# A change to a kernel

A Trainium2 kernel in raw Bass. Each change is traced through the code before it is run; then its result is given, and at the end why.

## The inputs

The reference program's inputs, by name, type and shape:

~~~text
x: float32 [6250, 128]
src: int32 [100000]
dst: int32 [100000]
edge_attr_128: float32 [100000, 128]
edge_type_8: int32 [100000]
L0_gnn_W: float32 [128, 128]
L0_gnn_b: float32 [128]
L0_gnn_We: float32 [128, 128]
L0_gnn_be: float32 [128]
L1_gnn_q_w: float32 [128, 128]
L1_gnn_q_b: float32 [128]
L1_gnn_k_w: float32 [128, 128]
L1_gnn_v_w: float32 [128, 128]
L1_gnn_out_w: float32 [128, 128]
L1_gnn_out_b: float32 [128]
L1_gnn_g1: float32 [128]
L1_gnn_b1: float32 [128]
L1_gnn_lin1_w: float32 [512, 128]
L1_gnn_lin1_b: float32 [512]
L1_gnn_lin2_w: float32 [128, 512]
L1_gnn_lin2_b: float32 [128]
L1_gnn_g2: float32 [128]
L1_gnn_b2: float32 [128]
L2_gnn_W1: float32 [8, 128, 256]
L2_gnn_root1: float32 [128, 256]
L2_gnn_b1: float32 [256]
L2_gnn_W2: float32 [8, 256, 128]
L2_gnn_root2: float32 [256, 128]
L2_gnn_b2: float32 [128]
L3_gnn_Wq: float32 [128, 128]
L3_gnn_bq: float32 [128]
L3_gnn_Wk: float32 [128, 128]
L3_gnn_bk: float32 [128]
L3_gnn_Wv: float32 [128, 128]
L3_gnn_bv: float32 [128]
L3_gnn_Wskip: float32 [128, 128]
L3_gnn_bskip: float32 [128]
L3_gnn_Wgate: float32 [256, 128]
L3_gnn_Wfuse: float32 [128, 128]
~~~

## The kernel

This version passes the check below. Parts that the changes do not touch are left out, as marked.

~~~python
from contextlib import ExitStack
import concourse.bass as bass
from concourse import mybir
P = 128
D = 128
N = 6250
E = 100000
NW = 50
NP = NW * P
REST = N - (N // P) * P
LASTW = N // P
T = 832
TB = 7
TA = TB * P
EP, EC = 125, E // 125
RELS = 8
# ... lines 17 to 19 left out
HID = 256
FF = 512
# ... lines 22 to 37 left out
class Semaphores:
    def __init__(self, nc):
        self.nc, self.out = nc, []
    def __call__(self, name):
        self.out.append(self.nc.alloc_semaphore(name=name))
# ... lines 43 to 71 left out
    def sb(self, name, shape, dt=F32):
        return self.ctx.enter_context(self.nc.sbuf_tensor(f"{self.name}_{name}", shape, dt))
    def ps(self, name, shape=(P, 512), dt=F32):
        return self.ctx.enter_context(self.nc.psum_tensor(f"{self.name}_{name}", list(shape), dt))
def survey(nc, g, sem, a):
# ... lines 77 to 79 left out
    with Stage(nc, "sv") as st:
# ... lines 81 to 84 left out
        digit, junk = st.sb("digit", [EP, EC], BF16), st.sb("junk", [EP, EC], BF16)
# ... lines 86 to 94 left out
        spare, order = st.sb("spare", [P, NW]), st.sb("order", [P, 1])
# ... lines 96 to 100 left out
        pf, ps = st.ps("pf"), st.ps("ps")
# ... lines 102 to 107 left out
        with nc.Block() as block:
            @block.sync
            def _(sp):
# ... lines 111 to 123 left out
                sp.dma_start(g.edges_d[:, E:E + P].unsqueeze(0), padi[:, :, :]).then_inc(copied, 16)
# ... lines 125 to 257 left out
def tables(nc, g, sem, a, early, scratch):
    W = 16
    GR = EC // W
    B8 = TB + 1
    K = NW // 5
# ... lines 263 to 268 left out
    g.acc0 = early.sb("acc0", [P, NW * (2 * D + RELS)])
    with Stage(nc, "tb") as st:
        raw = st.sb("raw", [P, B8, 3, P], I32)
        rawf = st.sb("rawf", [P, B8, 3, P])
        ok = st.sb("ok", [P, B8, P])
        keys = st.sb("keys", [P, TB, P])
        pads = st.sb("pads", [1, P])
        local = st.sb("local", [P, TB, P], BF16)
        less, var, rstd, shift = (st.sb(k, [P, NW]) for k in ("less", "var", "rstd", "shift"))
# ... lines 278 to 290 stand in the diff
        slot, turn_of = {}, {}
        for k in range(K):
            mine = [j for j in range(k) if (j in BY_ACT) == (k in BY_ACT)]
            slot[k], turn_of[k] = (0 if k in BY_ACT else 2) + len(mine) % 2, len(mine) // 2
        with nc.Block() as block:
            @block.sync
            def _(sp):
# ... lines 298 to 304 left out
                sp.dma_start(g.rows[:, :], g.rows_d).then_inc(out, 16)
                sp.wait_ge(out, 64)
                sp.wait_ge(keyed, 1)
                for b in range(TB):
                    n = min(P, T - b * P)
                    sp.dma_start(view(g.keys_d.tensor, P + b * P * P, [[P, n], [1, P]]), keys[0:n, b, :]).then_inc(kept, 16)
                    sp.dma_start(view(g.local_d.tensor, b * P * P, [[P, n], [1, P]]), local[0:n, b, :]).then_inc(kept, 16)
                sp.dma_start(view(g.keys_d.tensor, 0, [[P, 1], [1, P]]), pads[:, :]).then_inc(kept, 16)
                sp.dma_start(view(g.keys_d.tensor, P + T * P, [[P, 1], [1, P]]), pads[:, :]).then_inc(kept, 16)
                sp.wait_ge(kept, 16 * (2 * TB + 2))
                for b in range(TB):
                    n = min(P, T - b * P)
# ... lines 317 to 328 stand in the diff
            def _(pool):
                for k in (1, 0, 2):
                    for b in range(B8):
                        pool.indirect_dma_start(raw[:, b, k, :], None, g.edges_d.rearrange("k (e one) -> (k e) one", one=1),
                                                bass.IndirectOffsetOnAxis(g.starti[:, b:b + 1], 0),
# ... lines 334 to 337 left out
            def _(act):
                act.wait_ge(evened, 1)
                for v in range(NW):
                    if v >= 4:
                        act.wait_ge(squared, v - 3)
                    nc.scalar.activation(junk[:, v % 4, :], g.x[:, v * D:(v + 1) * D], ACT.Square, bias=less[:, v:v + 1],
# ... lines 344 to 350 left out
                for b in range(B8):
                    bank = pt[b % 2]
                    act.wait_ge(turned, b + 1)
                    if b == TB - 1:
                        nc.scalar.copy(g.late_src[:, :], bank[:, 0:P])
                        nc.scalar.copy(g.late[:, :, :].rearrange("p k e -> p (k e)"), bank[:, P:3 * P]).then_inc(taken, 1)
                    else:
                        bs = slice(min(b, TB - 1) * P, (min(b, TB - 1) + 1) * P)
                        nc.scalar.copy(g.src_i[:, bs], bank[:, 0:P])
                        nc.scalar.copy(g.dloc[:, bs], bank[:, P:2 * P])
                        nc.scalar.copy(g.rel[:, bs], bank[:, 2 * P:3 * P]).then_inc(taken, 1)
# ... lines 362 to 373 stand in the diff
                    pe.wait_ge(built, 2 * (i + 1))
                    for k in range(W):
                        mm = nc.tensor.matmul(ps[:, 0:NW], low[:, i % 2, :, k], high[:, i % 2, :, k],
                                              start=(i == 0 and k == 0), stop=(i == GR - 1 and k == W - 1))
                    mm.then_inc(counted, 1)
                    if LAY < i <= LAY + B8:
                        b = i - LAY - 1
                        if b == 0:
                            pe.wait_ge(laid, 1)
                        if b >= 2:
                            pe.wait_ge(taken, b - 1)
                        for k in range(3):
                            t = nc.tensor.transpose(pt[b % 2][:, k * P:(k + 1) * P], rawf[:, b, k, :], g.ident[:, :])
                        t.then_inc(turned, 1)
            @block.vector
            def _(dve):
# ... lines 390 to 392 left out
                nc.vector.tensor_copy(lows[:, :, :], g.iota[0:EP, :].unsqueeze(2).broadcast_to([EP, P, W]))
                c.step(nc.vector.tensor_copy(highs[:, :, :], g.iota[0:EP, 0:NW].unsqueeze(2).broadcast_to([EP, NW, W])))
# ... lines 395 to 398 left out
                for i in range(GR):
# ... lines 400 to 409 left out
                    if i == LAY:
# ... lines 411 to 423 left out
                        nc.vector.tensor_copy(local[:, :, :], rawf[:, 0:TB, 1, :]).then_inc(keyed, 1)
# ... lines 425 to 427 left out
                        nc.vector.tensor_copy(rawf[:, :, 2, :], raw[:, :, 2, :]).then_inc(laid, 1)
# ... lines 429 to 432 left out
                dve.wait_ge(counted, GR)
                nc.vector.tensor_scalar(nsrc[:, :], ps[:, 0:NW], 1.0, None, ALU.max).then_inc(asked, 1)
                dve.wait_ge(answered, 1)
                dve.wait_ge(scaled, 1)
                c.step(nc.vector.reciprocal(nsrc[:, :], nsrc[:, :]))
# ... lines 438 to 450 stand in the diff
    nc.vector.memset(key[T - (TB - 1) * P:, TB - 1, :], -1.0)
    c.step(nc.vector.tensor_scalar(edgei[:, :], g.tile_i[:, 0:1], S - 1, None, ALU.bitwise_and))
    c.step(nc.vector.tensor_copy(edge[:, :], edgei[:, :]))
    c.step(nc.vector.tensor_scalar(edge[:, :], edge[:, :], 0.0, FAR, ALU.is_equal, ALU.mult))
    dve.wait_ge(g.keys_in, 16 * TB)
    c.step(nc.vector.tensor_tensor(mask[:, :, 0, :], key[:, :, 1:P + 1], key[:, :, 0:P], ALU.not_equal))
    c.step(nc.vector.tensor_tensor(mask[:, :, 1, :], key[:, :, 1:P + 1], key[:, :, 2:P + 2], ALU.not_equal))
    c.step(nc.vector.tensor_scalar(mask[:, :, 0:2, :], mask[:, :, 0:2, :], FAR, None, ALU.mult))
    for b in range(TB):
        nc.vector.tensor_tensor_scan(mask[:, b, 2, :], mask[:, b, 0, :], least[:, :], 0.0, ALU.add, ALU.max)
        c.step(nc.vector.tensor_tensor_scan(mask[:, b, 3, ::-1], mask[:, b, 1, ::-1], least[:, :], 0.0,
                                            ALU.add, ALU.max))
    nc.vector.tensor_copy(ends[:, 0, :].unsqueeze(2), mask[:, :, 2, P - 1:P])
    nc.vector.tensor_copy(ends[:, 1, :].unsqueeze(2), mask[:, :, 3, 0:1])
    nc.vector.tensor_tensor(mask[:, :, 0, 0:1], mask[:, :, 0, 0:1],
                            edge[:, :].unsqueeze(1).broadcast_to([P, TB, 1]), ALU.min).then_inc(g.masked, 1)
def store_masks(g, act):
# ... lines 468 to 471 left out
    for b in range(TB):
        n = min(P, T - b * P)
        act.dma_start(view(g.mask_d.tensor, b * P * HS * 4 * P, [[HS * 4 * P, n], [4 * P, HS], [1, 4 * P]]),
                      g.mask[0:n, b, :, :].rearrange("p k e -> p (k e)").unsqueeze(1)
                      .broadcast_to([n, HS, 4 * P])).then_inc(g.masks_out, 16)
def sort_edges(nc, g, sem, src, dst, etype, attr):
    LO, HI = P, NW
    S = 4
    with Stage(nc, "so") as st:
# ... lines 481 to 483 left out
        digit, mask, run, pos, ones = (st.sb(k, [EP, EC]) for k in ("digit", "mask", "run", "pos", "ones"))
        posi = st.sb("posi", [EP, EC], I32)
        count, total, base = (st.sb(k, [EP, P]) for k in ("count", "total", "base"))
        before = st.sb("before", [EP, EP])
        pay_s, idx_s = st.sb("pay_s", [EP, S, 4], I32), st.sb("idx_s", [EP, S], I32)
        frow = st.sb("frow", [EP, S, D])
        ps, pb = st.ps("ps"), st.ps("pb")
# ... lines 491 to 494 left out
        kept = [sem(f"so_kept{s}") for s in range(S)]
        with nc.Block() as block:
            @block.sync
            def _(sp):
                with sp.If(sp.value_load(g.unsorted[0:1, 0:1], min_val=0, max_val=E) > 0):
# ... lines 500 to 509 left out
                    with sp.Fori(0, EC // S) as i:
                        for s in range(S):
                            sp.wait_ge(fetched[s], 16 * (i + 1))
                            sp.dma_start(view(g.attr_d.tensor, (i * S + s) * D, [[EC * D, EP], [1, D]]),
                                         frow[:, s, :]).then_inc(kept[s], 16)
                    for s in range(S):
                        sp.wait_ge(kept[s], 16 * (EC // S))
            @block.vector
            def _(dve):
                with dve.If(dve.value_load(g.unsorted[0:1, 0:1], min_val=0, max_val=E) > 0):
# ... lines 520 to 564 left out
                    nc.vector.tensor_copy(posi[:, :].unsqueeze(2), pay[:, :, 3:4]).then_inc(numbered, 1)
# ... lines 566 to 574 left out
            def _(pool):
                with pool.If(pool.value_load(g.unsorted[0:1, 0:1], min_val=0, max_val=E) > 0):
                    nc.gpsimd.iota(pay[:, :, 3:4], [[1, EC], [0, 1]], base=0, channel_multiplier=EC).then_inc(staged, 1)
                    def stage(i, s):
                        nc.gpsimd.tensor_copy(idx_s[:, s:s + 1], posi[:, bass.ds(i * S + s, 1)]).then_inc(staged, 1)
# ... lines 580 to 597 left out
                    with pool.Fori(0, EC // S) as i:
# ... lines 599 to 605 left out
                        for s in range(S):
                            pool.wait_ge(kept[s], 16 * (i + 1))
                            pool.nop(nofuse=True)
class Nodes:
    EACH = 5
    def __init__(self, nc, g, sem, st, name, weights, biases, transposed, scale, queries):
# ... lines 612 to 616 left out
        self.junk, self.ht, self.vk = st.sb("junk", [P, D]), st.sb("ht", [P, D]), st.sb("vk", [P, 2 * D])
        self.pairs = st.sb("pairs", [P, 2, self.EACH, 2, D])
        self.pt, self.po = st.ps("pt"), st.ps("po")
        (self.ld, self.ready, self.squared, self.rooted, self.scaled, self.normed, self.turned, self.moved, self.projected,
         self.biased, self.queried, self.stored, self.kept, self.joined, self.dv) = (
            sem(f"{name}_{k}") for k in ("ld", "ready", "squared", "rooted", "scaled", "normed", "turned", "moved",
# ... lines 623 to 650 left out
    def keep(self, sp, k):
        first = k - self.EACH + 1
        sp.wait_ge(self.joined, k + 1)
        sp.dma_start(self.g.late_d[:, first * 2 * D:(k + 1) * 2 * D],
                     self.pairs[:, k // self.EACH % 2, :, :, :].rearrange("p w k f -> p (w k f)")).then_inc(self.kept, 16)
    def store(self, sp, k):
        v = self.window(mybir.EngineType.SP, k)
        sp.wait_ge(self.biased, k + 1)
        sp.dma_start(self.g.pair_d[bass.ds(v * P, P), :], self.vk[:, :]).then_inc(self.stored, 16)
    def land(self, sp):
        sp.wait_ge(self.kept, 16 * (NW // self.EACH))
# ... lines 662 to 683 left out
    def join(self, dve, k):
        v = self.window(mybir.EngineType.DVE, k)
        dve.wait_ge(self.normed, k + 1)
        if k >= 2 * self.EACH:
            dve.wait_ge(self.kept, 16 * (k // self.EACH - 1))
        self.nc.vector.tensor_tensor(self.both_of(k), self.x_of(v), self.h_of(k), ALU.add).then_inc(self.joined, 1)
    def norm(self, act, k):
        v = self.window(mybir.EngineType.Activation, k)
        act.wait_ge(self.scaled, 2 * k + 2)
        if k >= 2 * self.EACH:
            act.wait_ge(self.kept, 16 * (k // self.EACH - 1))
# ... lines 695 to 697 left out
    def turn(self, pe, k):
# ... lines 699 to 701 left out
        self.nc.tensor.transpose(self.pt[:, 0:D], self.h_of(k), self.g.ident[:, :]).then_inc(self.turned, 1)
    def move(self, act, k):
        act.wait_ge(self.turned, k + 1)
        if k >= 1:
            act.wait_ge(self.projected, k)
        self.nc.scalar.copy(self.ht[:, :], self.pt[:, 0:D]).then_inc(self.moved, 1)
# ... lines 708 to 723 left out
def gather_nodes(nc, g, sem, name, table, index, coef, weights, biases, scale, queries):
    R = 32
    G = 4
    B = 6
    V = 4
    with Stage(nc, name) as st:
        rows = st.sb("rows", [P, R, D])
        sel = st.sb("sel", [P, V, G, P])
        ps = [st.ps(f"ps{b}") for b in range(B)]
        nodes = Nodes(nc, g, sem, st, name, weights, biases, False, scale, queries)
        gathered = [sem(f"{name}_g{r}") for r in range(R // G)]
        sel_made, summed, added = sem(name + "_sel"), sem(name + "_summed"), sem(name + "_added")
        with nc.Block() as block:
            @block.gpsimd
            def _(pool):
                for t in range(MOST):
                    n = t // G
                    if t >= R and t % G == 0:
                        pool.wait_ge(summed, t - R + G)
                    pool.indirect_dma_start(rows[:, t % R, :], None, table, bass.IndirectOffsetOnAxis(index[:, t:t + 1], 0)) \
                        .then_inc(gathered[n % (R // G)], 16)
# ... lines 745 to 763 left out
            def _(pe):
                pe.wait_ge(nodes.ready, 1)
                for t in range(T):
                    n, i, r = t // G, t // S, t % S
                    if t % G == 0:
                        pe.wait_ge(sel_made, n + 1)
                        if t < MOST:
                            pe.wait_ge(gathered[n % (R // G)], 16 * (G * (n // (R // G)) + min(G, MOST - t)))
                    if t % 2 == 0 and t >= B:
                        pe.wait_ge(added, t - B + 2)
                    nc.tensor.matmul(ps[t % B][:, 0:D], sel[:, n % V, t % G, :], rows[:, t % R, :],
                                     start=True, stop=True).then_inc(summed, 1)
# ... lines 776 to 783 left out
            def _(dve):
                windows = []
                def make_sel(n):
                    if n >= V:
                        dve.wait_ge(summed, G * (n - V + 1))
# ... lines 789 to 793 left out
                def add(t):
# ... lines 795 to 797 left out
                    if t % 2 == 0:
                        dve.wait_ge(summed, t + 2)
                    if t >= 1:
                        dve.wait_ge(added, t)
                    nc.vector.tensor_tensor(x, x, ps[t % B][:, 0:D], ALU.add).then_inc(added, 1)
# ... lines 803 to 821 left out
def gather_first(nc, g, sem, a, queries, own):
    R = 16
    G = 4
    B = 4
    H = 8
    N1 = T // R
    W0 = 2 * D + RELS
    WARM = 6
# ... lines 830 to 840 stand in the diff
                                      st.sb("has", [P, 1]))
        ndst, eps = st.sb("ndst", [P, 1]), st.sb("eps", [P, 1])
        zz = st.sb("z", [P, 4, D])
# ... lines 844 to 851 stand in the diff
        loaded = [sem(f"l0e_a{r}") for r in range(R)]
        (chosen, widened, summed, added, ld, dv, turned_w, ready, degreed, degreed_step, rooted0, scaled0, mixed, biased0, turned0, moved0,
         multiplied0, x_done, squared, rooted, scaled, normed, turned, moved, projected, queried, halved, multiplied,
         scored, x_kept, ht_kept, stored) = (
            sem("l0e_" + k) for k in (
                "chosen", "widened", "summed", "added", "ld", "dv", "turnw", "ready", "degreed", "dstep", "root0", "scaled0", "mixed", "biased0",
                "turned0", "moved0", "mult0", "x_done", "squared", "rooted", "scaled", "normed", "turned", "moved",
                "projected", "queried", "vk", "multiplied", "scored", "x_kept", "ht_kept", "stored"))
        def here(k):
            return 0 <= k < NW
        def reach(eng, one, value):
            if value > 0:
                eng.wait_ge(one, value)
        def cols(v, n=D):
            return bass.ds(v * n, n)
        with nc.Block() as block:
            @block.gpsimd
            def _(pool):
# ... lines 870 to 876 stand in the diff
                def keep_x(k):
                    if here(k):
                        v = window_of(nc, g, SP_, k)
                        sp.wait_ge(x_done, k + 1)
                        sp.dma_start(g.stash_d[:, cols(v)], g.x[:, cols(v)]).then_inc(x_kept, 16)
                def keep_turned(k):
                    if here(k):
                        v = window_of(nc, g, SP_, k)
                        sp.wait_ge(moved, k + 1)
                        sp.dma_start(g.stash_d[:, bass.ds(v * D + NP, D)], ht[:, :]).then_inc(ht_kept, 16)
                def store(k):
                    if here(k):
                        v = window_of(nc, g, SP_, k)
                        sp.wait_ge(halved, k + 1)
                        sp.dma_start(g.pair_d[bass.ds(v * P, P), :], vk[:, :]).then_inc(stored, 16)
                def steps(features):
                    def rows_of(i):
                        first = windows_of(nc, g, SP_, R * i, R, 0, E - P)
# ... lines 895 to 901 stand in the diff
                                keep_x(i - 5)
                    for i in range(WARM):
                        rows_of(i)
                    for i in range(WARM, N1):
                        rows_of(i)
# ... lines 907 to 925 left out
            def _(act):
                def widen(n, b):
                    act.wait_ge(chosen, n + 1)
                    reach(act, summed, G * (n - 1))
                    nc.scalar.copy(sel[:, b, :, :], narrow[:, b, :, :].rearrange("p n t -> p t n")).then_inc(widened, 1)
# ... lines 931 to 943 left out
                def move_sums(k):
                    act.wait_ge(turned0, k + 1)
                    reach(act, multiplied0, k)
                    nc.scalar.copy(zt[:, :, :].rearrange("p k f -> p (k f)"), pzt[:, 0:2 * D]).then_inc(moved0, 1)
# ... lines 948 to 968 left out
                def move(k):
                    act.wait_ge(turned, k + 1)
                    reach(act, projected, k)
                    reach(act, ht_kept, 16 * k)
                    nc.scalar.copy(ht[:, :], ph[:, 0:D]).then_inc(moved, 1)
# ... lines 974 to 1004 left out
            @block.tensor
            def _(pe):
                def tile(i, r):
                    if r % G == 0:
                        pe.wait_ge(widened, 4 * i + r // G + 1)
# ... lines 1010 to 1017 stand in the diff
                    pe.wait_ge(scaled0, 2 * k + 2)
                    reach(pe, moved0, k)
                    nc.tensor.transpose(pzt[:, 0:D], z[:, 0, :], g.ident[:, :])
                    nc.tensor.transpose(pzt[:, D:2 * D], z[:, 1, :], g.ident[:, :]).then_inc(turned0, 1)
                def multiply_sums(k):
                    pe.wait_ge(moved0, k + 1)
                    reach(pe, x_done, k)
                    nc.tensor.matmul(pz[:, 0:D], zt[:, 0, :], w0[:, 0, :], start=True, stop=False)
                    nc.tensor.matmul(pz[:, 0:D], zt[:, 1, :], w0[:, 1, :], start=False, stop=True).then_inc(multiplied0, 1)
                def turn(k):
                    pe.wait_ge(normed, k + 1)
                    reach(pe, moved, k)
                    nc.tensor.transpose(ph[:, 0:D], hc[:, :], g.ident[:, :]).then_inc(turned, 1)
                def project(k):
                    pe.wait_ge(moved, k + 1)
                    reach(pe, queried, k)
                    reach(pe, halved, k)
                    nc.tensor.matmul(pv[:, 0:3 * D], ht[:, :], w1[:, :], start=True, stop=True).then_inc(projected, 1)
                def steps(i, tiles=True):
                    for r in range(R):
# ... lines 1038 to 1063 left out
            def _(dve):
                c = Chain(dve, dv)
                def add(t, s, w):
                    dve.wait_ge(summed, t + 1)
                    reach(dve, added, t)
                    one = acc[:, bass.ds(w * W0, W0)]
# ... lines 1070 to 1079 stand in the diff
                held = {}
                def look_ahead(t0):
                    held["ws"] = windows_of(nc, g, DVE_, t0)
                def group(t0):
                    ws = held["ws"]
                    for s in range(G):
                        add(t0 + s, s, ws[s])
                def count(k, v):
                    reach(dve, scaled0, 2 * k)
                    reach(dve, rooted0, k)
                    base = 5 * k
                    nc.vector.tensor_reduce(deg[:, :], acc[:, bass.ds(v * W0 + 2 * D, RELS)], X, ALU.add).then_inc(degreed_step, 1)
# ... lines 1092 to 1118 left out
                def leave(k, v):
# ... lines 1120 to 1123 left out
                    nc.vector.tensor_copy(vk[:, :], pv[:, 0:2 * D]).then_inc(halved, 1)
                    dve.wait_ge(queried, k + 1)
                    dve.wait_ge(halved, k + 1)
                    nc.vector.tensor_tensor(prod[:, :], q, vk[:, D:], ALU.mult).then_inc(multiplied, 1)
# ... lines 1128 to 1185 left out
def after_first(nc, g, sem):
    W0 = 2 * D + RELS
# ... lines 1188 to 1209 left out
class Outputs:
# ... lines 1211 to 1215 left out
    def __init__(self, nc, g, sem, st, a, out, acc):
# ... lines 1217 to 1220 left out
        self.z, self.ht, self.xt = st.sb("o_z", [P, D]), st.sb("o_ht", [P, D]), st.sb("o_xt", [P, D])
# ... lines 1222 to 1224 left out
        (self.ld, self.halved, self.clamped, self.capped, self.shared, self.evened, self.turned, self.moved, self.mixed,
         self.biased, self.gated, self.acted, self.apart, self.weighed, self.done) = (
            sem(f"l3o_{k}") for k in ("ld", "halved", "clamped", "capped", "shared", "evened", "turned", "moved", "mixed",
# ... lines 1228 to 1250 left out
    def fetch(self, sp, j):
# ... lines 1252 to 1258 left out
        for i in range(2):
            at = self.window_rank(sp, i)
            sp.dma_start(self.pairs[j % 2][:, i, :, :].rearrange("p k f -> p (k f)"),
                         self.g.late_d[:, bass.ds(at * 2 * D, 2 * D)]).then_inc(self.landed[j % 2], 16)
# ... lines 1263 to 1267 left out
    def store(self, sp, k):
        if k == 0:
            sp.wait_ge(self.clamped, 1)
        if k < NW:
            v = windows_of(self.nc, self.g, mybir.EngineType.SP, k + P // 2, count=1, at=2 * TA, top=LASTW - 1)[0]
            sp.wait_ge(self.done, k + 1)
            sp.dma_start(self.out[bass.ds(v * P, P), :], self.res[:, k % 2, :]).then_inc(self.sent[k % 2], 16)
# ... lines 1275 to 1279 left out
        rows = min(P, N - v * P)
        sp.wait_ge(self.done, k + 1)
        sp.dma_start(self.out[v * P:v * P + rows, :], self.res[0:rows, k % 2, :]).then_inc(self.sent[k % 2], 16)
# ... lines 1283 to 1299 left out
    def move(self, act, k):
        act.wait_ge(self.turned, k + 1)
        if k >= 1:
            act.wait_ge(self.gated, k)
        self.nc.scalar.copy(self.ht[:, :], self.po[:, 0:D]).then_inc(self.moved, 1)
# ... lines 1305 to 1313 left out
    def turn(self, pe, k):
# ... lines 1315 to 1317 left out
        self.nc.tensor.transpose(self.po[:, 0:D], self.h_of(k), self.g.ident[:, :]).then_inc(self.turned, 1)
# ... lines 1319 to 1323 left out
    def gate(self, pe, k):
# ... lines 1325 to 1327 left out
        self.nc.tensor.matmul(self.po[:, 0:D], self.ht[:, :], self.wg[:, :], start=False, stop=True).then_inc(self.gated, 1)
# ... lines 1329 to 1345 left out
    def take_apart(self, dve, k):
        dve.wait_ge(self.acted, k + 1)
        self.nc.vector.tensor_tensor(self.diff[:, 0, :], self.gates[:, 1, :], self.h_of(k),
                                     ALU.subtract).then_inc(self.apart, 1)
# ... lines 1350 to 1362 left out
def attention_edges(nc, g, sem, name, heads, queries, first, acc, aw, outputs=None):
    HD = D // heads
    G = 4
    GS = S // G
    R = 48
    RG = R // G
    V = 4
# ... lines 1370 to 1374 left out
    with Stage(nc, name) as st:
        o = outputs(st) if late else None
        rows = g.xh[:, 0:R * 2 * D].rearrange("p (r f) -> p r f", f=2 * D)
# ... lines 1378 to 1380 left out
        sel = st.sb("sel", [P, V, G, P])
        narrow = st.sb("narrow", [P, 2, P, G], BF16)
        numbers, dloc16 = st.sb("numbers", [P, P, G], BF16), st.sb("dloc16", [P, T], BF16)
        ve = st.sb("ve", [P, V, G, aw])
        prod = st.sb("prod", [P, 2, G, D])
        mask = st.sb("mask", [P, 2, 4, P], BF16)
# ... lines 1387 to 1406 left out
        ps = [st.ps(f"ps{b}") for b in range(NB)]
# ... lines 1408 to 1419 left out
        def slot(t):
# ... lines 1421 to 1894 left out
def layer1(nc, g, sem, a, queries, own):
    H = 8
    AW = D + 2 * H
    K = FF // P
    G = 4
# ... lines 1900 to 1904 left out
    with Stage(nc, "l1") as st:
        with Stage(nc, "l1acc") as sacc:
# ... lines 1907 to 1911 left out
            with Stage(nc, "l1d") as sd:
# ... lines 1913 to 1948 left out
                with nc.Block() as block:
# ... lines 1950 to 2005 left out
                    def _(pe):
# ... lines 2007 to 2043 left out
                        def narrow(i):
# ... lines 2045 to 2152 left out
def messages(nc, g, sem, spare, w, rest, yt, yc, norm, ps):
    W = 4
    K = -(-NW // W)
    x3 = g.x[:, :].rearrange("p (w f) -> p w f", f=D)
    msg = spare.rearrange("p (b f) -> p b f", b=2)
    ht = rest[:, 0:2 * D].rearrange("p (b f) -> p b f", b=2)
    junk = rest[:, 2 * D:(2 + W) * D].rearrange("p (b f) -> p b f", b=W)
    total, less, var, rstd, shift = (rest[:, (2 + W) * D + k * NW:(2 + W) * D + (k + 1) * NW] for k in range(5))
    pt, pm, pz = ps[0:2], ps[2:6], ps[6:8]
    (dv, laid, back, left, meaned, squared, evened, rooted, scaled, normed, turned, moved, mult, tk_a, tk_d) = (
        sem("l2a_" + k) for k in ("dv", "laid", "back", "left", "meaned", "squared", "evened", "rooted", "scaled", "normed",
                                  "turned", "moved", "mult", "tka", "tkd"))
# ... lines 2165 to 2167 left out
    with nc.Block() as block:
# ... lines 2169 to 2177 left out
        def _(act):
# ... lines 2179 to 2214 left out
            for v in range(NW):
# ... lines 2216 to 2220 left out
                for b in range(2):
                    act.wait_ge(mult, 4 * v + b + 1)
                    nc.scalar.copy(msg[:, v % 2, b * 512:(b + 1) * 512], pm[b][:, :]).then_inc(tk_a, 1)
# ... lines 2224 to 2232 left out
        def _(pe):
            def turn_back(k):
                lo, hi = of_group(k)
                pe.wait_ge(laid, k + 1)
                if k >= 2:
                    pe.wait_ge(left, k - 1)
# ... lines 2239 to 2241 left out
            def turn(v):
# ... lines 2243 to 2245 left out
                nc.tensor.transpose(pt[v % 2][:, 0:D], g.h[:, v * D:(v + 1) * D], g.ident[:, :]).then_inc(turned, 1)
# ... lines 2247 to 2262 left out
        def _(dve):
            c = Chain(dve, dv)
            def leave(k):
                lo, hi = of_group(k)
                dve.wait_ge(back, k + 1)
                nc.vector.tensor_tensor(g.x[:, lo * D:hi * D], g.x[:, lo * D:hi * D], pz[k % 2][:, 0:(hi - lo) * D],
                                        ALU.add).then_inc(left, 1)
            def mean(k):
                lo, hi = of_group(k)
                dve.wait_ge(left, k + 1)
# ... lines 2273 to 2305 left out
def gather_relations(nc, g, sem, name, table, index, width, acc, a):
    R = 16
    G = 4
    B = 5
    LAG = 3
    K3 = 3 * RELS
    with Stage(nc, name) as st:
        rows = st.sb("rows", [P, R, width])
        sel = st.sb("sel", [P, 2, G, P])
# ... lines 2315 to 2318 left out
        of_rel, of_cnt = st.sb("of_rel", [P, S, K3]), st.sb("of_cnt", [P, S, K3])
        ps = [st.ps(f"ps{b}") for b in range(B)]
# ... lines 2321 to 2325 left out
        hc, ht = st.sb("hc", [P, HID]), st.sb("ht", [P, 2, HID])
# ... lines 2327 to 2329 left out
        gathered = [sem(f"{name}_g{r}") for r in range(R)]
        local_in = [sem(f"{name}_local{b}") for b in range(2)]
        dv, split, selt_made, counted, marked, weighed, coef_made, sel_made, summed, added = (
            sem(f"{name}_{k}") for k in ("dv", "split", "selt", "counted", "marked", "weighed", "coef", "sel", "summed",
                                         "added"))
        ld, picked, turned, moved, rooted, mult, taken, biased, rtaken, own_out, own_turned, own_moved = (
            sem(f"{name}_{k}") for k in ("ld", "picked", "turned", "moved", "rooted", "mult", "taken", "biased", "rtaken",
                                         "own_out", "own_turned", "own_moved"))
        stored, zeroed = [sem(f"{name}_stored{b}") for b in range(2)], sem(f"{name}_zeroed")
        with nc.Block() as block:
            @block.gpsimd
            def _(pool):
                for t in range(MOST):
                    if t >= R and t % G == 0:
                        pool.wait_ge(summed, t - R + G)
                    pool.indirect_dma_start(rows[:, t % R, :], None, table,
                                            bass.IndirectOffsetOnAxis(index[:, t:t + 1], 0)).then_inc(gathered[t % R], 16)
            @block.sync
            def _(sp):
                def store(k):
                    v = window_of(nc, g, mybir.EngineType.SP, k)
                    sp.wait_ge(taken, 2 * k + 2)
                    sp.dma_start(g.msg2_d[bass.ds(v * P, P), :], msg[:, k % 2, :]).then_inc(stored[k % 2], 16)
# ... lines 2353 to 2374 left out
            def _(act):
# ... lines 2376 to 2380 left out
                for k in range(NW):
                    v = window_of(nc, g, mybir.EngineType.Activation, k)
                    nc.scalar.copy(xc[:, :], g.h[:, bass.ds(v * D, D)]).then_inc(own_out, 1)
                    act.wait_ge(added, tiles_before(k))
                    if k >= 1:
                        act.wait_ge(turned, k)
                    nc.scalar.copy(hc[:, :], acc[:, bass.ds(v * HID, HID)]).then_inc(picked, 1)
                    act.wait_ge(own_turned, k + 1)
                    nc.scalar.copy(xt[:, :], px).then_inc(own_moved, 1)
                    act.wait_ge(turned, k + 1)
# ... lines 2391 to 2399 left out
                    for b in range(2):
                        act.wait_ge(mult, 2 * k + b + 1)
                        nc.scalar.copy(msg[:, k % 2, b * 512:(b + 1) * 512], pm[:, :]).then_inc(taken, 1)
            @block.tensor
            def _(pe):
# ... lines 2405 to 2421 left out
                def turn(k):
# ... lines 2423 to 2429 left out
                    mm.then_inc(turned, 1)
# ... lines 2431 to 2436 left out
                def multiply(k, b):
                    pe.wait_ge(taken, 2 * k + b)
# ... lines 2439 to 2445 left out
                for t in range(T):
# ... lines 2447 to 2449 left out
                    if t >= B:
                        pe.wait_ge(added, t - B + 1)
                    if t < MOST:
                        pe.wait_ge(gathered[t % R], 16 * (t // R + 1))
                    nc.tensor.matmul(ps[t % B][:, 0:width], sel[:, t // G % 2, t % G, :], rows[:, t % R, :],
                                     start=True, stop=True).then_inc(summed, 1)
# ... lines 2456 to 2476 left out
            def _(dve):
# ... lines 2478 to 2484 left out
                def mark(s):
                    if s >= 1:
                        dve.wait_ge(weighed, s)
                    nc.vector.tensor_tensor(of_rel[:, :, :],
                                            g.rel[:, s * S:(s + 1) * S].unsqueeze(2).broadcast_to([P, S, K3]),
                                            g.third[:, :, :].rearrange("p k r -> p (k r)").unsqueeze(1)
                                            .broadcast_to([P, S, K3]), ALU.is_equal).then_inc(marked, 1)
                def weigh(s):
# ... lines 2493 to 2496 left out
                    nc.vector.tensor_tensor(of_cnt[:, :, :], pn[:, 0:S * K3].rearrange("p (s r) -> p s r", s=S),
                                            of_rel[:, :, :], ALU.mult).then_inc(weighed, 1)
                def make_coef(s):
                    dve.wait_ge(weighed, s + 1)
                    nc.vector.tensor_reduce(g.coef[:, s * S:(s + 1) * S], of_cnt[:, :, :], X, ALU.add).then_inc(coef_made, 1)
                def add(t, w):
                    dve.wait_ge(summed, t + 1)
# ... lines 2504 to 2506 left out
                    nc.vector.tensor_tensor(part, part, ps[t % B][:, 0:width], ALU.add).then_inc(added, 1)
# ... lines 2508 to 2527 left out
                for n in range(T // G):
# ... lines 2529 to 2533 left out
                    if n >= 2:
                        dve.wait_ge(summed, (n - 1) * G)
# ... lines 2536 to 2562 left out
def layer2(nc, g, sem, a):
    with Stage(nc, "l2") as st:
        acc = st.sb("acc", [P, NW * HID])
        gather_relations(nc, g, sem, "l2e", g.msg1_d.rearrange("n (r f) -> (n r) f", r=RELS), g.msg_i, HID, acc, a)
def layer3(nc, g, sem, a, out):
    H = 2
    AW = D + H
    with Stage(nc, "l3") as st:
        acc = st.sb("acc", [P, NW * AW])
        with Stage(nc, "l3t") as tables:
            queries = tables.sb("queries", [P, NP])
            gather_nodes(nc, g, sem, "l2f", g.msg2_d.rearrange("n (r f) -> (n r) f", r=RELS), g.msg_i, g.coef,
# ... lines 2575 to 2581 left out
def gnn_stack(nc, a, out):
    with ExitStack() as ctx:
        sem = Semaphores(nc)
        def sb(name, shape, dt=F32):
            return ctx.enter_context(nc.sbuf_tensor(name, shape, dt))
# ... lines 2587 to 2590 left out
        g.xh = sb("xh", [P, 2 * NP])
        g.x, g.h = g.xh[:, 0:NP], g.xh[:, NP:2 * NP]
        g.src_i, g.msg_i = sb("src_i", [P, TA], I32), sb("msg_i", [P, TA], I32)
        g.dloc, g.rel, g.coef = sb("dloc", [P, TA]), sb("rel", [P, TA]), sb("coef", [P, TA])
        g.edges_d = nc.dram_tensor("edges_d", (3, E + P), I32, kind="Internal").ap()
        g.unsorted = sb("unsorted", [1, 1], I32)
        g.pass_d = [nc.dram_tensor(f"pass{k}_d", (E, 4), I32, kind="Internal").ap() for k in range(2)]
        g.attr_d = nc.dram_tensor("attr_d", (E, D), F32, kind="Internal").ap()
        g.rows = sb("rows", [1, 2 * TA + P], I32)
        g.deg = sb("deg", [P, NW])
# ... lines 2601 to 2607 stand in the diff
        g.local_d = nc.dram_tensor("local_d", (T * P,), BF16, kind="Internal").ap()
        g.mask_d = nc.dram_tensor("mask_d", (T * HS, 4 * P), BF16, kind="Internal").ap()
        g.ends_d = nc.dram_tensor("ends_d", (2, TA), F32, kind="Internal").ap()
        g.identb = sb("identb", [P, P], BF16)
        g.lead, g.rest = sb("lead", [P, NS]), sb("rest", [P, NS])
        g.by_head, g.of_head, g.by_tile = sb("by_head", [P, HS]), sb("of_head", [HS, P]), sb("by_tile", [P, S])
        g.third = sb("third", [P, 3, RELS])
# ... lines 2615 to 2617 left out
        g.msg1_d = nc.dram_tensor("msg1_d", (NP, RELS * HID), F32, kind="Internal").ap()
        g.msg2_d = nc.dram_tensor("msg2_d", (NP, RELS * D), F32, kind="Internal").ap()
# ... lines 2620 to 2625 left out
        queries, own = first.sb("queries", [P, NP]), first.sb("own", [P, NW * 8])
        with Stage(nc, "early") as early:
            g.mask = early.sb("mask", [P, TB, 4, P], BF16)
# ... lines 2629 to 2659 left out
~~~

## The check

Each version is built for the chip and then run in the instruction-level simulator with its race detector on. The run must end, and the outputs must be finite and agree with the reference within bounds. A version can fail by a data race, a semaphore race, a deadlock, NaN or inf, wrong values, a read of memory that it has not written, or a refusal by the build. The simulator fills memory that was never written with NaN and refuses most reads of bytes that still belong to an earlier tile.

## Change 1, to the kernel above

~~~diff
--- before.py
+++ after.py
@@ -278,13 +278,16 @@
         nsrc, rstd2, shift2 = (st.sb(k, [P, NW]) for k in ("nsrc", "rstd2", "shift2"))
         junk = scratch[:, 0:4 * D].rearrange("p (b f) -> p b f", b=4)
         hn = scratch[:, 4 * D:24 * D].rearrange("p (b w f) -> p b w f", b=4, w=5)
+        spare = scratch[:, 24 * D:24 * D + 3 * 960].bitcast(BF16)
+        pieces = [spare[:, 1920 * b:1920 * (b + 1)].rearrange("p (w j f) -> p w j f", w=5, j=3) for b in range(3)]
+        pieces.append(g.mask[:, :, :, :].rearrange("p a b c -> p (a b c)")[:, 0:1920].rearrange("p (w j f) -> p w j f", w=5, j=3))
         ps = st.ps("ps")
         pt = [st.ps("pt0"), st.ps("pt1")]
         (dv, built, counted, squared, evened, rooted, scaled, normed, asked, answered, scaled2, sent_a, sent_d,
-         laid, turned, taken, keyed, kept, out) = (
+         laid, turned, taken, keyed, kept, out, headed, left, middled, tailed) = (
             sem("tb_" + k) for k in ("dv", "built", "counted", "squared", "evened", "rooted", "scaled", "normed",
                                      "asked", "answered", "scaled2", "sent_a", "sent_d", "laid", "turned", "taken",
-                                     "keyed", "kept", "out"))
+                                     "keyed", "kept", "out", "headed", "left", "middled", "tailed"))
         got = [sem(f"tb_got{k}") for k in range(3)]
         hn_out = [sem(f"tb_hn_out{b}") for b in range(4)]
         BY_ACT = (0, 3, 6)
@@ -317,12 +320,9 @@
                     sp.dma_start(g.key[0:n, b, :], view(g.keys_d.tensor, P + b * P * P - 1, [[P, n], [1, P + 2]])) \
                         .then_inc(g.keys_in, 16)
                 for k in range(K):
-                    if k in BY_ACT:
-                        sp.wait_ge(sent_a, 5 * (BY_ACT.index(k) + 1))
-                    else:
-                        sp.wait_ge(sent_d, len([j for j in range(k + 1) if j not in BY_ACT]))
+                    sp.wait_ge(tailed, k + 1)
                     sp.dma_start(g.node_d[k * 5 * P:(k + 1) * 5 * P, :].rearrange("(w p) f -> p w f", p=P),
-                                 hn[:, slot[k], :, :]).then_inc(hn_out[slot[k]], 16)
+                                 pieces[slot[k]].rearrange("p w j f -> p w (j f)")).then_inc(hn_out[slot[k]], 16)
                 for b in range(4):
                     sp.wait_ge(hn_out[b], 16 * len([k for k in range(K) if slot[k] == b]))
             @block.gpsimd
@@ -362,12 +362,28 @@
                 act.wait_ge(asked, 1)
                 nc.scalar.activation(nsrc[:, :], nsrc[:, :], ACT.Sqrt).then_inc(answered, 1)
                 act.wait_ge(scaled2, 1)
-                for k in BY_ACT:
+                def scale_rows(k):
                     if turn_of[k]:
                         act.wait_ge(hn_out[slot[k]], 16 * turn_of[k])
                     for v in range(5 * k, 5 * k + 5):
                         nc.scalar.activation(hn[:, slot[k], v % 5, :], g.x[:, v * D:(v + 1) * D], ACT.Relu,
                                              bias=shift2[:, v:v + 1], scale=rstd2[:, v:v + 1]).then_inc(sent_a, 1)
+                def take_head(k):
+                    if k in BY_ACT:
+                        act.wait_ge(sent_a, 5 * (BY_ACT.index(k) + 1))
+                    else:
+                        act.wait_ge(sent_d, len([j for j in range(k + 1) if j not in BY_ACT]))
+                    nc.scalar.copy(pieces[slot[k]][:, :, 0, :], hn[:, slot[k], :, :]).then_inc(headed, 1)
+                def take_middle(k):
+                    act.wait_ge(left, k + 1)
+                    nc.scalar.copy(pieces[slot[k]][:, :, 1, :], hn[:, slot[k], :, :]).then_inc(middled, 1)
+                for k in range(K + 1):
+                    if k in BY_ACT:
+                        scale_rows(k)
+                    if k < K:
+                        take_head(k)
+                    if k >= 1:
+                        take_middle(k - 1)
             @block.tensor
             def _(pe):
                 for i in range(GR):
@@ -438,13 +454,27 @@
                 c.step(nc.vector.tensor_tensor(rstd2[:, :], rstd[:, :], nsrc[:, :], ALU.mult))
                 nc.vector.tensor_tensor(shift2[:, :], shift[:, :], nsrc[:, :], ALU.mult).then_inc(scaled2, 1)
                 dve.wait_ge(normed, NW)
-                for k in range(K):
-                    if k not in BY_ACT:
-                        if turn_of[k]:
-                            dve.wait_ge(hn_out[slot[k]], 16 * turn_of[k])
-                        nc.vector.tensor_tensor(
-                            hn[:, slot[k], :, :], g.h[:, 5 * k * D:5 * (k + 1) * D].rearrange("p (w f) -> p w f", f=D),
-                            nsrc[:, 5 * k:5 * (k + 1)].unsqueeze(2).broadcast_to([P, 5, D]), ALU.mult).then_inc(sent_d, 1)
+                def scale_rows(k):
+                    if turn_of[k]:
+                        dve.wait_ge(hn_out[slot[k]], 16 * turn_of[k])
+                    nc.vector.tensor_tensor(
+                        hn[:, slot[k], :, :], g.h[:, 5 * k * D:5 * (k + 1) * D].rearrange("p (w f) -> p w f", f=D),
+                        nsrc[:, 5 * k:5 * (k + 1)].unsqueeze(2).broadcast_to([P, 5, D]), ALU.mult).then_inc(sent_d, 1)
+                def take_from(k):
+                    dve.wait_ge(headed, k + 1)
+                    nc.vector.tensor_tensor(hn[:, slot[k], :, :], hn[:, slot[k], :, :], pieces[slot[k]][:, :, 0, :],
+                                            ALU.subtract).then_inc(left, 1)
+                def take_tail(k):
+                    dve.wait_ge(middled, k + 1)
+                    nc.vector.tensor_tensor(pieces[slot[k]][:, :, 2, :], hn[:, slot[k], :, :], pieces[slot[k]][:, :, 1, :],
+                                            ALU.subtract).then_inc(tailed, 1)
+                for k in range(-1, K + 1):
+                    if 0 <= k + 1 < K and k + 1 not in BY_ACT:
+                        scale_rows(k + 1)
+                    if 0 <= k < K:
+                        take_from(k)
+                    if k >= 1:
+                        take_tail(k - 1)
 def make_masks(nc, g, dve, c):
     key, least, edge, edgei, ends, mask = g.key, g.least, g.edge, g.edgei, g.ends, g.mask
     nc.vector.memset(least[:, :], 100.0 * FAR)
@@ -830,11 +860,11 @@
     acc, table = g.acc0, g.node_d
     DVE_, ACT_, SP_ = mybir.EngineType.DVE, mybir.EngineType.Activation, mybir.EngineType.SP
     with Stage(nc, "l0e") as st:
-        rows = st.sb("rows", [P, R, 2 * D])
+        near, far = st.sb("near", [P, R, 3 * D], BF16), st.sb("far", [P, R, D])
         sel = st.sb("sel", [P, 2, G, P])
         narrow = st.sb("narrow", [P, 2, P, G], BF16)
         numbers, dloc16 = st.sb("numbers", [P, P, G], BF16), st.sb("dloc16", [P, T], BF16)
-        of_rel = st.sb("of_rel", [P, 2, G, RELS])
+        of_rel = st.sb("of_rel", [P, 2, G, RELS], BF16)
         w0, b0 = st.sb("w0", [P, 2, D]), st.sb("b0", [P, 2, D])
         w1, bq = st.sb("w1", [P, 3 * D]), st.sb("bq", [P, D])
         deg, both, part, more, has = (st.sb("deg", [P, 1]), st.sb("both", [P, 2]), st.sb("part", [P, 2]), st.sb("more", [P, 1]),
@@ -844,8 +874,8 @@
         z, zt, wraw = zz[:, 0:2, :], zz[:, 2:4, :], zz[:, :, :].rearrange("p k f -> p (k f)")
         total, less, var = st.sb("total", [P, 1]), st.sb("less", [P, 1]), st.sb("var", [P, 1])
         rstd, shift = st.sb("rstd", [P, 1]), st.sb("shift", [P, 1])
-        junk, hc, ht = st.sb("junk", [P, D]), st.sb("hc", [P, D]), st.sb("ht", [P, D])
-        vk, prod = st.sb("vk", [P, 2 * D]), st.sb("prod", [P, D])
+        junk, hc, ht = g.coef[:, 3 * D:4 * D], st.sb("hc", [P, D]), st.sb("ht", [P, D])
+        vk, prod = g.coef[:, 0:2 * D], g.coef[:, 2 * D:3 * D]
         ps = [st.ps(f"ps{b}") for b in range(B)]
         pzt, pz, ph, pv = st.ps("pzt"), st.ps("pz"), st.ps("ph"), st.ps("pv")
         gathered = [sem(f"l0e_g{r}") for r in range(R)]
@@ -870,7 +900,7 @@
                 for t in range(T):
                     if t >= R and t % G == 0:
                         pool.wait_ge(summed, t - R + G)
-                    pool.indirect_dma_start(rows[:, t % R, 0:D], None, table,
+                    pool.indirect_dma_start(near[:, t % R, :], None, table,
                                             bass.IndirectOffsetOnAxis(g.src_i[:, t:t + 1], 0)).then_inc(gathered[t % R], 16)
             @block.sync
             def _(sp):
@@ -895,7 +925,7 @@
                         for r in range(R):
                             e0 = first[r]
                             reach(sp, summed, R * (i - 1) + r + 1)
-                            sp.dma_start(rows[:, r, D:2 * D], features[bass.ds(e0, P), :]).then_inc(loaded[r], 16)
+                            sp.dma_start(far[:, r, :], features[bass.ds(e0, P), :]).then_inc(loaded[r], 16)
                             if r == 8:
                                 keep_turned(i - 6)
                                 store(i - 6)
@@ -1010,8 +1040,11 @@
                     reach(pe, added, R * i + r - B + 1)
                     pe.wait_ge(gathered[r], 16 * (i + 1))
                     pe.wait_ge(loaded[r], 16 * (i + 1))
-                    nc.tensor.matmul(ps[r % B][:, 0:2 * D], sel[:, r // G % 2, r % G, :], rows[:, r, :], start=True, stop=True)
-                    nc.tensor.matmul(ps[r % B][:, 2 * D:W0], sel[:, r // G % 2, r % G, :], of_rel[:, r // G % 2, r % G, :],
+                    few = narrow[:, r // G % 2, :, r % G]
+                    nc.tensor.matmul(ps[r % B][:, 2 * D:W0], few, of_rel[:, r // G % 2, r % G, :], start=True, stop=True)
+                    for j in range(3):
+                        nc.tensor.matmul(ps[r % B][:, 0:D], few, near[:, r, j * D:(j + 1) * D], start=(j == 0), stop=(j == 2))
+                    nc.tensor.matmul(ps[r % B][:, D:2 * D], sel[:, r // G % 2, r % G, :], far[:, r, :],
                                      start=True, stop=True).then_inc(summed, 1)
                 def turn_sums(k):
                     pe.wait_ge(mixed, k + 1)
@@ -1070,10 +1103,10 @@
                     nc.vector.tensor_tensor(one, one, ps[s][:, 0:W0], ALU.add).then_inc(added, 1)
                 def choose(n, b):
                     reach(dve, widened, n - 1)
+                    reach(dve, summed, G * (n - 1))
                     nc.vector.tensor_tensor(
                         narrow[:, b, :, :], dloc16[:, bass.ds(G * n, G)].unsqueeze(1).broadcast_to([P, P, G]),
                         numbers[:, :, :], ALU.is_equal)
-                    reach(dve, summed, G * (n - 1))
                     nc.vector.tensor_tensor(
                         of_rel[:, b, :, :], g.rel[:, bass.ds(G * n, G)].unsqueeze(2).broadcast_to([P, G, RELS]),
                         g.iota[:, 0:RELS].unsqueeze(1).broadcast_to([P, G, RELS]), ALU.is_equal).then_inc(chosen, 1)
@@ -2601,7 +2634,7 @@
         g.count = sb("count", [P, NW * RELS])
         g.rows_d = nc.dram_tensor("rows_d", (1, 2 * TA + P), I32, kind="Internal").ap()
         g.keys_d = nc.dram_tensor("keys_d", (P + T * P + P,), F32, kind="Internal").ap()
-        g.node_d = nc.dram_tensor("node_d", (NP, D), F32, kind="Internal").ap()
+        g.node_d = nc.dram_tensor("node_d", (NP, 3 * D), BF16, kind="Internal").ap()
         g.pair_d = nc.dram_tensor("pair_d", (NP, 2 * D), F32, kind="Internal").ap()
         g.stash_d = nc.dram_tensor("stash_d", (P, 2 * NP), F32, kind="Internal").ap()
         g.late_d = nc.dram_tensor("late_d", (P, NW * 2 * D), F32, kind="Internal").ap()
~~~

### Trace

1. The diff, in order.
 - Hunk 1 (`tables`): adds `spare` (scratch columns 24*D to 24*D+2880, bitcast to BF16), four `pieces` views of 1920 BF16 (the last over `g.mask`), and semaphores `headed`, `left`, `middled`, `tailed`.
 - Hunk 2 (SP): the store waits on `tailed` and sends `pieces[slot[k]]` instead of `hn`.
 - Hunk 3 (ACT): `scale_rows`, `take_head`, `take_middle` in a loop over 11 trips.
 - Hunk 4 (DVE): `scale_rows`, `take_from`, `take_tail` in a loop from -1 to 10.
 - Hunk 5 (`gather_first`): `rows` becomes `near` (BF16, 3*D) and `far`; `of_rel` becomes BF16.
 - Hunk 6: `junk`, `vk`, `prod` become slices of `g.coef`.
 - Hunks 7 and 8: the gather goes into `near`, the feature load into `far`.
 - Hunk 9 (PE): five matmuls per tile into `ps[r % B]`.
 - Hunk 10 (`choose`): the `summed` wait moves above the write of `narrow`.
 - Hunk 11: `g.node_d` becomes (NP, 3*D) BF16.

2. Shapes of hunk 1. `hn` covers columns 4*128 to 24*128, which is 2560 = 4*5*128. `spare` has 2880 FP32 columns, so 5760 BF16, exactly three pieces of 5*3*128 = 1920. Its end is column 5952. The `scratch` argument's call is left out. `g.mask` holds 7*4*128 = 3584 BF16 per partition, so 1920 fit.

3. Does the loan of `g.mask` meet its real writer? `make_masks` writes it; its call line is left out. The store loop ends with `sp.wait_ge(hn_out[b], 16 * len(...))` for every slot, so the piece is fully read by the end of the `tables` block. No printed line of that block writes the mask, so nothing printed collides.

4. Slot table. K = 50 // 5 = 10 and `BY_ACT = (0, 3, 6)`. For ACT's groups: k=0 gets slot 0 turn 0, k=3 slot 1 turn 0, k=6 slot 0 turn 1. The others are 1, 2, 4, 5, 7, 8, 9, with `2 + len(mine) % 2` and `len(mine) // 2`: k=1 slot 2 turn 0, k=2 slot 3 turn 0, k=4 slot 2 turn 1, k=5 slot 3 turn 1, k=7 slot 2 turn 2, k=8 slot 3 turn 2, k=9 slot 2 turn 3.

5. First trips of the new pipeline. DVE at k=-1 skips `scale_rows(0)` because 0 is in `BY_ACT`. ACT at k=0 runs five activations, waits `sent_a` ≥ 5, writes the head and raises `headed` to 1. DVE at k=0 runs `scale_rows(1)`, which raises `sent_d` to 1, then `take_from(0)` on `headed` ≥ 1, raising `left` to 1. ACT at k=1 waits `sent_d` ≥ 1, takes head 1, then `take_middle(0)` on `left` ≥ 1. DVE at k=1 runs `scale_rows(2)`, `take_from(1)`, `take_tail(0)` on `middled` ≥ 1, and `tailed` becomes 1. SP sends group 0. Each read of `hn` or `pieces` written by the other engine follows that engine's semaphore, so data order holds here.

6. Can `pieces[slot]` be overwritten while an earlier store reads it? ACT writes head k only after `sent_a` or `sent_d` for k. The scaling before that passed `wait_ge(hn_out[slot[k]], 16 * turn_of[k])`, the full count of the earlier stores on that slot. That closes the overwrite, but it makes the scaling depend on an earlier `take_tail`.

7. When is that earlier tail issued? On DVE, trip k runs `scale_rows(k + 1)`, then `take_from(k)`, then `take_tail(k - 1)`. The store of group j needs `sp.wait_ge(tailed, j + 1)`, hence `take_tail(j)`, issued at trip j+1.
 - Group 4 is scaled at trip 3 and needs store 1; tail 1 is at trip 2. Fine.
 - Group 5 is scaled at trip 4 and needs store 2; tail 2 is at trip 3. Fine.
 - Group 7 is scaled at trip 6 and needs store 4; tail 4 is at trip 5. Fine.
 - Group 8 is scaled at trip 7 and needs store 5; tail 5 is at trip 6. Fine.
 - Group 9 is scaled at trip 8 and needs store 7; tail 7 is also at trip 8, after the scaling.

8. The last case in numbers. At DVE trip k=8, `0 <= 9 < 10` and 9 is not in `BY_ACT`, so `scale_rows(9)` comes first. `turn_of[9]` is 3, so it issues `dve.wait_ge(hn_out[2], 48)`. The stores on slot 2 are those of groups 1, 4, 7 and 9, each adding 16. Before group 9's own store, 48 needs groups 1, 4 and 7. SP holds group 7 at `wait_ge(tailed, 8)`. `tailed` is raised only by `take_tail`; by the end of trip 7, tails 0 to 6 have run, so it is 7. The eighth is `take_tail(7)`, behind the blocked wait in the same DVE stream. `hn_out[2]` stays at 32.

9. Could something else free it? `hn_out` is incremented only by the SP store in the printed lines, and ACT does not touch `tailed`. ACT itself ends at `take_head(9)`, waiting for `sent_d` ≥ 7, which `scale_rows(9)` would raise. The old loop had no such cycle: the old store of group 7 waited on `sent_d` ≥ 5, raised by the scaling of 7 itself, earlier in program order. The closed pair is therefore created by the tail being one trip behind, where groups 7 and 9 are only two apart on one slot. Elsewhere a `BY_ACT` group lies between, which makes the distance three.

10. ACT's own reuse: `scale_rows(6)` waits `hn_out[0]` ≥ 16, from store 0, whose tail runs at DVE trip 1. That needs only middle 0, issued at ACT trip 1. It closes.

11. PE hunk. The count matmul, three near matmuls and the far matmul share one bank in disjoint columns 256:264, 0:128 and 128:256. The Trainium skill's PSUM page says `first_mm` clears the bank's written bits, not data. The near group finishes its three parts before the far `start=True`, so no open sum loses its bits. Operand pairs match: BF16 with BF16, FP32 with FP32. `summed` rises once per tile on the last matmul, and matmuls complete in program order.

12. `narrow` is now read by PE. `choose(n)` waits `summed` ≥ G*(n-1) before rewriting the buffer used by n-2, whose tiles end at index G*(n-1)-1. The read is ordered through `chosen`, then `widened`. Closed.

13. Remaining places. `near` and `node_d` agree in width and dtype, and all 6400 rows of `node_d` are addressed by the ten stores. Three BF16 parts of an FP32 value lose little. The `g.coef` slices end at 512 of 896 columns, and the printed writer `make_coef` belongs to the later layer 2. Space: `near` plus `far` is 20480 bytes against 16384, less 2048 and 128, a growth of 1920 bytes; the total cannot be formed from the printed lines.

14. Weighing. The cycle of step 8 holds on every schedule, within `tables`, before any changed line of `gather_first` runs. No earlier race was found in steps 2 to 6. The unseen risks are a space refusal or an overlap inside `scratch`. The forecast is that DVE stops at `wait_ge(hn_out[2], 48)`, SP at `wait_ge(tailed, 8)` and ACT at `sent_d` ≥ 7: a deadlock.

Verdict before the run: it deadlocks (chance of passing: 3 in 100).

### Result

The version deadlocked.

~~~text
DeadlockException: Deadlock detected!
simulate(): machine quiescent with 14 timeline(s) still parked — deadlock:
  Core 0: SP waits for DVE, DVE waits for SP.
  The program has branches, so an instruction said to be still to come may never run.
  Core 0: SP is stuck at I-1031 (DMACopy, kernel.py:324): tb_tailed (Sem125) is 7 and must be >= 8. DVE I-2490 (TensorTensor, kernel.py:469) would add 1, but comes 2 instructions after I-2486, where DVE is stuck; 2 more instructions would add to it.
~~~

## Trying a fix

Step 8 found it: `tb_tailed` at 7 with 8 wanted is SP before group 7's store, and DVE's parked instruction is ahead of `take_tail(7)`. The repair is to issue that tail before `scale_rows(9)`; reordering the trip keeps the pipeline and buffers. No other printed loop repeats it.

~~~diff
--- before.py
+++ after.py
@@ -470,10 +470,10 @@
                                             ALU.subtract).then_inc(tailed, 1)
                 for k in range(-1, K + 1):
-                    if 0 <= k + 1 < K and k + 1 not in BY_ACT:
-                        scale_rows(k + 1)
                     if 0 <= k < K:
                         take_from(k)
                     if k >= 1:
                         take_tail(k - 1)
+                    if 0 <= k + 1 < K and k + 1 not in BY_ACT:
+                        scale_rows(k + 1)
 def make_masks(nc, g, dve, c):
     key, least, edge, edgei, ends, mask = g.key, g.least, g.edge, g.edgei, g.ends, g.mask
~~~

At trip 8, `take_from(8)` needs head 8, whose rows were scaled at trip 7, and `take_tail(7)` needs middle 7, which ACT issues before asking for group 9. Store 7 then brings `hn_out[2]` to 48 and frees `scale_rows(9)`. Every other reuse has its tail earlier too, so no new cycle appears. The build already fitted. The remaining risk is a fault in `gather_first` or in the loans of `g.mask` and `g.coef`, which the deadlock hid. Chance of passing: 87 in 100.

The patched version passed the check.

The run confirms that the cycle is gone and that the check finds nothing else; the patched version was not run on a chip. The patch cures the fault and drops no wait. It gives up an overlap: in each trip that scales a group on DVE, the scaling now stands behind the wait on `headed` and, from trip 1 on, the wait on `middled`, though only group 9 needed the move. The `gather_first` hunks passed with it, but no run tested one alone.

## Why change 1 failed

The deciding rule comes from the code: a wait blocks the later instructions of its engine's stream, so no instruction that the wait depends on may stand behind it. Before the change, a store waited only for its own group's scaling, which stands in its engine's stream ahead of the wait of the slot's next user. A chip would hang too, on any timing (not run). The Trainium skill's page on debugging hangs names an unsatisfiable set of semaphore waits as a usual cause.

The trace in hindsight. The forecast was right, and steps 7 and 8 decided it; the message confirms the value of `tailed`, while that of `hn_out[2]` follows from the code. Step 9's remark that the distance elsewhere is three fits slots 2 and 3; on slot 0, groups 0 and 6 are six apart, which changes nothing in the verdict.

Steps 3 and 13 rest on left-out lines, for the call of `make_masks` and for other users of `g.coef`; step 2 leaves the `scratch` call open. The patched version keeps the loans of `g.mask`, `scratch` and `g.coef`, and the PE tile, so in the simulator these doubts did not fail the check. That settles nothing about the chip. The trace named no second fault, and the run showed none.

To carry over. When a stage is delayed by a trip in a pipeline with reused slots, check for each slot that no step on which the release by its previous user depends, directly or through other engines, stands behind the wait for that slot in the waiting engine's stream, above all where two users stand closest, as groups 7 and 9 do here.
